# A change to a kernel

A Trainium2 kernel in raw Bass. Each change is traced through the code before it is run; then its result is given, and at the end why.

## The inputs

From the reference program:

~~~python
kernel_name = 'mk_xattn_ffn_d1_seqx_r4_c6ec25'
~~~

The reference program's inputs, by name, type and shape:

~~~text
x: float32 [16, 128, 256]
ctx_1024: float32 [16, 128, 256]
L0_xattn_wqg: float32 [256]
L0_xattn_bqg: float32 [256]
L0_xattn_wkg: float32 [256]
L0_xattn_bkg: float32 [256]
L0_xattn_wvg: float32 [256]
L0_xattn_bvg: float32 [256]
L0_xattn_wql: float32 [256]
L0_xattn_bql: float32 [256]
L0_xattn_wkl: float32 [256]
L0_xattn_bkl: float32 [256]
L0_xattn_wvl: float32 [256]
L0_xattn_bvl: float32 [256]
L0_xattn_wp: float32 [256]
L0_xattn_bp: float32 [256]
L0_ffn_gate_w: float32 [256, 8]
L0_ffn_w1: float32 [8, 256, 1024]
L0_ffn_b1: float32 [8, 1024]
L0_ffn_w2: float32 [8, 1024, 256]
L0_ffn_b2: float32 [8, 256]
~~~

## The kernel

This version passes the check below. Parts that the changes do not touch are left out, as marked.

~~~python
from contextlib import ExitStack
import concourse.bass as bass
from concourse import mybir
ALU = mybir.AluOpType
ACT = mybir.ActivationFunctionType
AX = mybir.AxisListType
F32 = mybir.dt.float32
I32 = mybir.dt.int32
BF16 = mybir.dt.bfloat16
F16 = mybir.dt.float16
P = 128
EPS = 1e-5
BIG = 3.0e38
def after(eng, sem, value):
    if not isinstance(value, int) or value > 0:
        eng.wait_ge(sem, value)
def run_steps(eng, first, last, steady_from, steady_to, step):
    for i in range(first, steady_from):
        step(i, i)
    pairs = (steady_to - steady_from) // 2
    with eng.Fori(0, pairs) as pair:
        for u in range(2):
            step(pair * 2 + (steady_from + u), steady_from + u)
    for i in range(steady_from + 2 * pairs, last):
        step(i, i)
def xattn_moe_kernel(nc, x, ctx_in, wqg, bqg, wkg, bkg, wvg, bvg, wql, bql, wkl, bkl, wvl, bvl, wp, bp,
                     gate_w, w1, b1, w2, b2, out):
    T, _, D = x.shape
    E, _, F = w1.shape
    C = D // P
    FC = F // P
    NH = 4
    HD = D // NH
    TOKENS = T * P
    NB = 2 * TOKENS // P + E - 1
    ROWS = TOKENS + P
    SCALE = float(D) ** -0.5
    GROUPS = 4
    TG = T // GROUPS
    xn_dram = nc.dram_tensor("xn_rows", (ROWS, D + E), F32, kind="Internal").ap()
    acc_dram = nc.dram_tensor("acc_rows", (ROWS, D), F32, kind="Internal").ap()
    out_rows = out.rearrange("b s d -> (b s) d")
    with ExitStack() as ctx:
        def sb(name, shape, dt=F32):
            return ctx.enter_context(nc.sbuf_tensor(name, shape, dt))
        def sem(name):
            return ctx.enter_context(nc.semaphore(name))
        W1 = sb("W1", [P, E, C, F])
        W2 = sb("W2", [P, E, FC, D])
        X = sb("X", [P, T, D])
        XW = X[:, :, :].rearrange("p t d -> p (t d)")\
            .rearrange("p (n c f) -> p n c f", n=2, c=C)
        CX = sb("CX", [P, 2, NH, 2, HD])
        def carver(whole):
            used = [0]
            def piece(*shape):
                n = 1
                for s in shape:
                    n *= s
                a = whole[:, used[0]:used[0] + n]
                used[0] += n
                names = "abcd"[:len(shape)]
                return a.rearrange(f"p ({' '.join(names)}) -> p {' '.join(names)}", **dict(zip(names, shape)))
            return piece
        shared = sb("shared", [P, 30 * D])
        att = carver(shared)
        rout = carver(shared)
        exs = carver(shared)
        QW = att(2, D)
        QB = att(2, D)
        KW = att(2, D)
        KB = att(2, D)
        BP = att(D)
        ident = sb("ident", [P, P])
        ones = sb("ones", [P, P], BF16)
        notri = sb("notri", [P, P], BF16)
        vrows = sb("vrows", [NH * 2 + C, P])
        vcols = sb("vcols", [P, NH * 2 + C])
        b2rows = sb("b2rows", [E, D])
# ... lines 80 to 82 left out
        b1T = sb("b1T", [P, E * FC])
        GW = sb("GW", [P, C, E])
        half = sb("half", [P, 1])
# ... lines 86 to 95 left out
        rsum = sb("rsum", [P, 2, 4])
        rinv = sb("rinv", [P, 2, 4])
        rw = sb("rw", [P, 2, 4])
        aT = att(C, P)
        vT = att(2, NH, P)
        xn = sb("xn", [P, 2, D])
        xnT = sb("xnT", [P, C, P])
# ... lines 103 to 138 left out
        V = rout(2 * T * NB // 2)[:, :].bitcast(F16).rearrange("p (t b) -> p t b", b=NB)
# ... lines 140 to 143 left out
        gix = sb("gix", [P, 2], I32)
        six = sb("six", [P, 2], I32)
        XG = exs(2, D + E)
        XT = exs(2, C, P)
        hb = exs(FC, P)
        hT = exs(2, FC, P)
        Y = exs(2, D)
        B2 = sb("B2", [3, E, D], BF16)
        ones3 = sb("ones3", [3, P], BF16)
        ps = [ctx.enter_context(nc.psum_tensor(f"bank{n}", [P, 512], F32)) for n in range(8)]
# ... lines 154 to 159 left out
        pMisc = ps[6][:, T * E:3 * T * E]
        pTok = ps[7][:, 0:NB]
        pHT = [[ps[2 * n + m][:, :].rearrange("p (c n) -> p c n", n=P) for m in range(2)] for n in range(2)]
        pY = [ps[4][:, 0:D], ps[5][:, 0:D]]
        pGT = ps[6][:, 0:D].rearrange("p (c n) -> p c n", c=C)
        x_in = [sem(f"x_in{g}") for g in range(GROUPS)]
        c_in = [sem(f"c_in{n}") for n in range(2)]
        kc_in, qc_in, bp_in, v_in, w_in = sem("kc_in"), sem("qc_in"), sem("bp_in"), sem("v_in"), sem("w_in")
# ... lines 168 to 174 left out
        made = sem("made")
        zeroed = sem("zeroed")
        kscaled = sem("kscaled")
        vtr, vcopied = sem("vtr"), sem("vcopied")
        st1a, st1, rsa, rs_ok = sem("st1a"), sem("st1"), sem("rsa"), sem("rs_ok")
        qmul, q_ok, kmul, k_ok, xb_ok = sem("qmul"), sem("q_ok"), sem("kmul"), sem("k_ok"), sem("xb_ok")
        s_ok, max_ok, exp_ok, inv_ok, rw_ok, pr_ok = (sem("s_ok"), sem("max_ok"), sem("exp_ok"), sem("inv_ok"),
                                                      sem("rw_ok"), sem("pr_ok"))
# ... lines 183 to 191 left out
        comb_mul, comb_ok, comb_out, v_ok = sem("comb_mul"), sem("comb_ok"), sem("comb_out"), sem("v_ok")
        gix_ok, six_ok = sem("gix_ok"), sem("six_ok")
        xg_ok = [sem(f"xg_ok{n}") for n in range(2)]
        got_w = sem("got_w")
        gt_ok, gts_ok, h_ok, hb_ok, gelu_ok, y_ok, ys_ok, added = (
            sem("gt_ok"), sem("gts_ok"), sem("h_ok"), sem("hb_ok"), sem("gelu_ok"), sem("y_ok"), sem("ys_ok"),
            sem("added"))
        MADE = 14
        RS_FIRST = -3
        A_FIRST, A_LAST = -4, T + 4
        A_FROM, A_TO = 4, T - 4
        B_LAST = NB + 2
        B_FROM, B_TO = 3, NB - 2
        B_TO -= (B_TO - B_FROM) % 2
        assert (A_TO - A_FROM) % 2 == 0
        def tile_on(i):
            return not isinstance(i, int) or 0 <= i < T
        def block_on(i):
            return not isinstance(i, int) or 0 <= i < NB
        def group_loaded(eng, sems, t):
            if isinstance(t, int):
                eng.wait_ge(sems[t // TG], 16)
            else:
                for s in sems:
                    eng.wait_ge(s, 16)
        block = ctx.enter_context(nc.Block())
        @block.sync
        def _(sp):
            def load_group(dst, src, g, s):
                sp.dma_start(dst[:, g * TG:(g + 1) * TG, :],
                             src[g * TG:(g + 1) * TG].rearrange("t p d -> p t d")).then_inc(s, 16)
            def load_ctx(t, n):
                for r in range(2):
                    sp.dma_start(CX[:, n, :, r, :], ctx_in[bass.ds(t, 1)].rearrange("a p (h e) -> p (a h) e", e=HD))\
                      .then_inc(c_in[n], 16)
# ... lines 227 to 236 left out
            sp.wait_ge(zeroed, 1)
            sp.dma_start(xn_dram[TOKENS:ROWS, :], pr.rearrange("p n a d -> p (n a d)")[:, 0:D + E]).then_inc(zero_out, 16)
            sp.dma_start(acc_dram[TOKENS:ROWS, :], pr[:, 0].rearrange("p a d -> p (a d)")).then_inc(zero_out, 16)
            def tiles(i, u):
                t = i + 4
                if tile_on(t) and not (isinstance(t, int) and t < 2):
                    sp.wait_ge(k_ok, t - 1)
                    sp.wait_ge(ct_ok, t - 1)
                    load_ctx(t, u % 2)
                t = i - 1
                if tile_on(t):
                    sp.wait_ge(x1_ok, t + 1)
                    sp.dma_start(acc_dram[bass.ds(t * P, P), :], X[:, bass.ds(t, 1), :].rearrange("p a d -> p (a d)"))\
                      .then_inc(x1_out, 16)
                t, n = i - 2, u % 2
                if tile_on(t):
                    sp.wait_ge(xn_ok, t + 1)
                    sp.dma_start(xn_dram[bass.ds(t * P, P), 0:D], xn[:, n, :]).then_inc(xn_out[n], 16)
                j = i
                if tile_on(j):
                    sp.dma_start(W1[:, :, :, :].rearrange("p e c f -> p (e c) f")[:, bass.ds(j, 1), :]
                                 .rearrange("p a f -> p (a f)"),
                                 w1.rearrange("e (c p) f -> (e c) p f", p=P)[bass.ds(j, 1)]
                                 .rearrange("a p f -> p (a f)")).then_inc(w_in, 16)
                    sp.dma_start(W2[:, :, :, :].rearrange("p e (h c) d -> p (e h) c d", h=2)[:, bass.ds(j, 1)]
                                 .rearrange("p a c d -> p (a c) d"),
                                 w2.rearrange("e (h c p) d -> (e h) p c d", h=2, p=P)[bass.ds(j, 1)]
                                 .rearrange("a p c d -> p (a c) d")).then_inc(w_in, 16)
            run_steps(sp, -2, T + 2, A_FROM, A_TO, tiles)
            sp.wait_ge(comb_ok, 1)
            sp.dma_start(xn_dram[0:TOKENS, D:D + E].rearrange("(t p) e -> p t e", p=P), comb).then_inc(comb_out, 16)
            sp.wait_ge(expert_ok, 1)
            sp.wait_ge(x1_out, 16 * T)
            sp.wait_ge(w_in, 16 * 2 * T)
            def stage(b, n):
                if block_on(b):
                    e = sp.value_load(expert[0:1, bass.ds(b, 1)], min_val=0, max_val=E - 1)
                    after(sp, h_ok, 2 * (b - 1))
                    if isinstance(b, int) and b == 1:
                        sp.wait_ge(xg_ok[0], 16)
                    sp.dma_start(XW[:, n], W1[:, bass.ds(e, 1)].rearrange("p a c f -> p (a c) f"))\
                      .then_inc(w1s_in[n], 16)
            run_steps(sp, 0, NB, B_FROM, B_TO, lambda i, u: stage(i, u % 2))
            TH = TG // 2
            sp.wait_ge(added, 16 * NB)
            for g in range(2 * GROUPS):
                rows = slice(g * TH * P, (g + 1) * TH * P)
                sp.dma_start(X[:, g * TH:(g + 1) * TH, :], acc_dram[rows, :].rearrange("(t p) d -> p t d", p=P))\
                  .then_inc(acc_in[g], 16)
            sp.wait_ge(res_out, 16 * 2 * GROUPS)
        @block.gpsimd
        def _(pool):
# ... lines 289 to 291 left out
            pool.memset(pr, 0.0).then_inc(zeroed, 1)
            pool.memset(half[:, :], -0.5).then_inc(made, 1)
            pool.memset(eps[:, :], EPS).then_inc(made, 1)
            pool.memset(ident[:, :], 0.0).then_inc(made, 1)
            pool.memset(ones[:, :], 1.0).then_inc(made, 1)
            pool.wait_ge(made, 4)
            pool.affine_select(out=ident[:, :], in_=ident[:, :], compare_op=ALU.not_equal, fill=1.0, base=0,
                               pattern=[[-1, P]], channel_multiplier=1).then_inc(made, 1)
            pool.memset(notri[:, :], 0.0).then_inc(zeroed, 1)
            pool.wait_ge(zeroed, 2)
            pool.affine_select(out=notri[:, :], in_=notri[:, :], compare_op=ALU.is_ge, fill=-1.0, base=-1,
                               pattern=[[1, P]], channel_multiplier=-1).then_inc(made, 1)
            pool.iota(iotaB128[:, :], pattern=[[P, NB]], base=0, channel_multiplier=0,
                      allow_small_or_imprecise_dtypes=True).then_inc(made, 1)
            pool.iota(iotaE[:, :], pattern=[[1, E]], base=-E, channel_multiplier=0,
                      allow_small_or_imprecise_dtypes=True).then_inc(made, 1)
            pool.iota(iotaB[:, :], pattern=[[1, NB]], base=0, channel_multiplier=0,
                      allow_small_or_imprecise_dtypes=True).then_inc(made, 1)
            pool.iota(iotaR[:, :], pattern=[[1, P]], base=0, channel_multiplier=0,
                      allow_small_or_imprecise_dtypes=True).then_inc(made, 1)
            pool.iota(tokid[:, :], pattern=[[P, T]], base=-TOKENS, channel_multiplier=1,
                      allow_small_or_imprecise_dtypes=True).then_inc(made, 1)
            pool.iota(slotno[:, :], pattern=[[0, 1]], base=0, channel_multiplier=1,
                      allow_small_or_imprecise_dtypes=True).then_inc(made, 1)
# ... lines 316 to 320 left out
            def attention(i, u):
# ... lines 322 to 338 left out
                if tile_on(t):
# ... lines 340 to 343 left out
                    pool.tensor_tensor(k[:, n].rearrange("p g (h e) -> p g h e", e=HD), c,
                                       KW.rearrange("p g (h e) -> p g h e", e=HD), ALU.mult).then_inc(kmul, 1)
                    pool.wait_ge(kmul, t + 1)
                    pool.tensor_tensor(k[:, n], k[:, n], KB[:, :, :], ALU.add).then_inc(k_ok, 1)
                t = i
                if tile_on(t):
                    xt = X[:, bass.ds(t, 1), :].rearrange("p a d -> p (a d)")
                    pool.wait_ge(q_ok, t + 1)
                    pool.wait_ge(bp_in, 16)
                    pool.tensor_tensor(xt, xt, BP[:, :], ALU.add).then_inc(xb_ok, 1)
            run_steps(pool, A_FIRST, A_LAST, A_FROM, A_TO, attention)
            def by_expert(a):
                return a.rearrange("p (t o) -> p t o", o=1).broadcast_to([P, T, E])
            pool.wait_ge(w_ok, 2)
            pool.tensor_tensor(comb, mk[0], by_expert(wk2[:, 0, :]), ALU.mult).then_inc(comb_mul, 1)
            pool.tensor_tensor(combB, mk[1], by_expert(wk2[:, 1, :]), ALU.mult).then_inc(comb_mul, 1)
            pool.wait_ge(comb_mul, 2)
            pool.tensor_tensor(comb, comb, combB, ALU.add).then_inc(comb_ok, 1)
            for n in range(2):
                pool.wait_ge(ohb_ok, 1)
# ... lines 364 to 369 left out
            pool.wait_ge(xn_out[0], 16 * (T // 2))
            def experts(i, u):
                b, n = i + 2, u % 2
                if block_on(b):
                    after(pool, xg_ok[n], 8 * (b - n))
                    pool.tensor_copy(gix[:, n:n + 1], row_of[:, bass.ds(b, 1)]).then_inc(gix_ok, 1)
                    pool.wait_ge(xn_out[1], 16 * (T // 2))
                    pool.wait_ge(gix_ok, b + 1)
                    after(pool, gt_ok, b - 1)
                    after(pool, got_w, b - 1)
                    pool.sem_inc(waited_pool, 1)
                    pool.indirect_dma_start(out=XG[:, n, :], out_offset=None, in_=xn_dram,
                                            in_offset=bass.IndirectOffsetOnAxis(ap=gix[:, n:n + 1], axis=0))\
                        .then_inc(xg_ok[n], 16)
                b, n = i - 2, u % 2
                if block_on(b):
                    after(pool, added, 16 * b)
                    pool.tensor_copy(six[:, n:n + 1], row_of[:, bass.ds(b, 1)]).then_inc(six_ok, 1)
                    pool.wait_ge(x1_out, 16 * T)
                    pool.wait_ge(six_ok, b + 1)
                    pool.wait_ge(ys_ok, b + 1)
                    pool.sem_inc(waited_pool, 1)
                    pool.indirect_dma_start(out=acc_dram,
                                            out_offset=bass.IndirectOffsetOnAxis(ap=six[:, n:n + 1], axis=0),
                                            in_=Y[:, n, :], in_offset=None, compute_op=ALU.add,
                                            bounds_check=ROWS - 1, oob_is_err=True).then_inc(added, 16)
            run_steps(pool, -2, B_LAST, B_FROM, B_TO, experts)
        @block.scalar
        def _(act):
            for r, (wv, bv) in enumerate(((wvg, bvg), (wvl, bvl))):
                for m, src in enumerate((wv, bv)):
                    act.dma_start(vrows[m * NH:(m + 1) * NH, r * HD:(r + 1) * HD], src.rearrange("(h e) -> h e", e=HD))\
                       .then_inc(v_in, 16)
            act.dma_start(vrows[2 * NH:2 * NH + C, :], wp.rearrange("(c p) -> c p", p=P)).then_inc(v_in, 16)
            act.dma_start(b1rows[:, :], b1.rearrange("e (c p) -> (e c) p", p=P)).then_inc(v_in, 16)
            act.dma_start(GW[:, :, :], gate_w.rearrange("(c p) e -> p c e", p=P)).then_inc(v_in, 16)
            act.dma_start(b2rows[:, :], b2).then_inc(b2_in, 16)
            act.wait_ge(vtr, 2)
            act.activation(vcols[:, :], pMisc[:, 0:2 * NH + C], ACT.Copy).then_inc(vcopied, 1)
            act.activation(b1T[:, :], pMisc[:, 64:64 + E * FC], ACT.Copy).then_inc(vcopied, 1)
            act.wait_ge(vcopied, 2)
            act.activation(vcols[:, 2 * NH:], vcols[:, 2 * NH:], ACT.Copy, scale=2.0).then_inc(vcopied, 1)
            def attention(i, u):
                t = i - 1
                if tile_on(t):
                    act.wait_ge(at_ok, t + 1)
                    after(act, o_ok, t)
                    act.activation(aT, pAT, ACT.Copy).then_inc(as_ok, 1)
                t, n = i, u % 2
                if tile_on(t):
                    act.wait_ge(max_ok, t + 1)
                    after(act, pr_ok, t - 1)
                    for a in range(4):
                        act.activation(ex[:, n, a, :], pS[n][:, a // 2, a % 2, :], ACT.Exp, bias=nmax[:, n, a:a + 1],
                                       accum_out=rsum[:, n, a:a + 1]).then_inc(exp_ok, 1)
                t = i - 3
                if tile_on(t):
                    act.wait_ge(xt_ok, t + 1)
                    after(act, l_ok, t)
                    act.activation(xnT[:, :, :], pXT, ACT.Copy).then_inc(xts_ok, 1)
                t, n = i + 1, (u + 1) % 2
                if tile_on(t):
                    act.wait_ge(ct_ok, t + 1)
                    after(act, o_ok, t - 1)
                    for h in range(NH):
                        act.activation(vT[:, n, h, :], pCT[n][:, h, :], ACT.Identity,
                                       bias=vcols[:, NH + h:NH + h + 1], scale=vcols[:, h:h + 1]).then_inc(vt_ok, 1)
            run_steps(act, A_FIRST, A_LAST, A_FROM, A_TO, attention)
            act.wait_ge(b2_cut, 5)
            for r in range(3):
                act.dma_start(B2[r:r + 1, :, :], b2part[:, r, :]).then_inc(b2_placed, 16)
            act.wait_ge(gap_ok, 1)
            act.activation(ew, sel, ACT.Exp).then_inc(gate_exp, 1)
            def experts(i, u):
                b, n = i, u % 2
                if block_on(b):
                    after(act, y_ok, b - 1)
                    for m in range(2):
                        act.wait_ge(hb_ok, 2 * b + (m + 1))
                        act.activation(hT[:, n, 4 * m:4 * m + 4, :], hb[:, 4 * m:4 * m + 4, :], ACT.Gelu)\
                           .then_inc(gelu_ok, 1)
            run_steps(act, 0, B_LAST, B_FROM, B_TO, experts)
            TH = TG // 2
            for g in range(2 * GROUPS):
                rows = slice(g * TH * P, (g + 1) * TH * P)
                act.wait_ge(acc_in[g], 16)
                act.dma_start(out_rows[rows, :].rearrange("(t p) d -> p t d", p=P), X[:, g * TH:(g + 1) * TH, :])\
                   .then_inc(res_out, 16)
        @block.vector
        def _(dve):
            dve.wait_ge(kc_in, 16 * 4)
            dve.tensor_scalar(KW[:, :, :], KW[:, :, :], SCALE, None, ALU.mult).then_inc(kscaled, 1)
            dve.tensor_scalar(KB[:, :, :], KB[:, :, :], SCALE, None, ALU.mult).then_inc(kscaled, 1)
            def attention(i, u):
                t, n = i, u % 2
# ... lines 465 to 505 left out
                if tile_on(t):
                    dve.wait_ge(inv_ok, t + 1)
                    dve.wait_ge(vcopied, 3)
                    dve.tensor_tensor(rw[:, n, :].rearrange("p (c g) -> p c g", c=C),
                                      rinv[:, n, :].rearrange("p (c g) -> p c g", c=C),
                                      vcols[:, 2 * NH:].rearrange("p (c o) -> p c o", o=1).broadcast_to([P, C, 2]),
                                      ALU.mult).then_inc(rw_ok, 1)
                    dve.wait_ge(rw_ok, t + 1)
                    after(dve, at_ok, t - 1)
                    dve.wait_ge(zero_out, 32)
                    dve.tensor_tensor(pr[:, n], ex[:, n],
                                      rw[:, n, :].rearrange("p (a b) -> p a b", b=1).broadcast_to([P, 4, HD]),
                                      ALU.mult).then_inc(pr_ok, 1)
                t, n = i - 1, u % 2
                if tile_on(t):
                    xt = X[:, bass.ds(t, 1), :].rearrange("p a d -> p (a d)")
                    dve.wait_ge(xb_ok, t + 1)
                    dve.wait_ge(o_ok, t + 1)
                    dve.tensor_tensor(xt, pO, xt, ALU.add).then_inc(x1_ok, 1)
                    dve.wait_ge(x1_ok, t + 1)
                    after(dve, st2, t)
# ... lines 527 to 530 left out
                    after(dve, rsa, t + (1 - RS_FIRST))
                    dve.sem_inc(waited_dve, 1)
                    dve.bn_aggr(mv[:, n, 1, :], st6[:, 1, :]).then_inc(st2, 1)
            run_steps(dve, A_FIRST, A_LAST, A_FROM, A_TO, attention)
            dve.wait_ge(b2_in, 16)
            cuts = [0]
            def cut(ins):
                ins.then_inc(b2_cut, 1)
                cuts[0] += 1
                dve.wait_ge(b2_cut, cuts[0])
# ... lines 541 to 546 left out
            def chain(ins):
                ins.then_inc(route, 1)
                steps[0] += 1
                dve.wait_ge(route, steps[0])
            def over_e(a):
                return a.rearrange("p (t o) -> p t o", o=1).broadcast_to([P, T, E])
# ... lines 553 to 601 left out
            for h in range(N2 // 4):
                dve.tensor_tensor(ohR[:, 4 * h:4 * h + 4, :],
                                  iotaR[:, :].rearrange("p (o s) -> p o s", o=1).broadcast_to([P, 4, P]),
                                  slots[:, 4 * h:4 * h + 4].broadcast_to([P, 4, P]), ALU.is_equal).then_inc(ohr_ok, 1)
                if h == 1:
                    chain(dve.tensor_tensor(cmpb, iotaB128[:, :].rearrange("p (b o) -> p b o", o=1)
# ... lines 608 to 610 left out
                    chain(dve.tensor_reduce(ebf[:, :], cmpb, AX.X, ALU.add))
                    dve.tensor_scalar(expert[:, :], ebf[:, :], float(E - 1), None, ALU.min).then_inc(expert_ok, 1)
            dve.wait_ge(table_mm, N2)
            chain(dve.tensor_scalar(tv[:, :], pTok, 0.0, slotno[:, 0:1], ALU.is_ge, ALU.mult))
            dve.scalar_tensor_tensor(out=row_of[:, :], in0=pTok, scalar=float(TOKENS), in1=tv[:, :],
                                     op0=ALU.add, op1=ALU.add).then_inc(tok_ok, 1)
            dve.wait_ge(tok_ok, 1)
            dve.wait_ge(expert_ok, 1)
            def experts(i, u):
                b, n = i + 1, (u + 1) % 2
                if block_on(b):
                    dve.wait_ge(gt_ok, b + 1)
                    after(dve, h_ok, 2 * (b - 1))
                    dve.tensor_copy(XT[:, n], pGT).then_inc(gts_ok, 1)
                b, n = i, u % 2
                if block_on(b):
                    e = dve.value_load(expert[0:1, bass.ds(b, 1)], min_val=0, max_val=E - 1)
                    after(dve, ys_ok, b - 1)
                    dve.wait_ge(xg_ok[n], 8 * (b + 2 - n))
                    dve.tensor_copy(w_of[:, n:n + 1], XG[:, n, bass.ds(e + D, 1)]).then_inc(got_w, 1)
                    for m in range(2):
                        dve.wait_ge(h_ok, 2 * b + (m + 1))
                        after(dve, gelu_ok, 2 * b + (m - 1) if not isinstance(b, int) else 2 * b + m - 1)
                        dve.tensor_tensor(hb[:, 4 * m:4 * m + 4, :], pHT[n][m],
                                          b1T[:, bass.ds(e * FC + 4 * m, 4)].rearrange("p (c o) -> p c o", o=1)
                                          .broadcast_to([P, 4, P]), ALU.add).then_inc(hb_ok, 1)
                b, n = i - 1, (u - 1) % 2
                if block_on(b):
                    dve.wait_ge(y_ok, b + 1)
                    after(dve, added, 16 * (b - 1))
                    dve.wait_ge(got_w, b + 1)
                    dve.tensor_scalar(Y[:, n, :], pY[n], w_of[:, n:n + 1], None, ALU.mult).then_inc(ys_ok, 1)
            run_steps(dve, -1, B_LAST, B_FROM, B_TO, experts)
        @block.tensor
        def _(pe):
            pe.wait_ge(made, MADE)
            pe.wait_ge(v_in, 16 * 7)
            pe.transpose(pMisc[:, 0:2 * NH + C], vrows[:, :], ident[0:2 * NH + C, 0:2 * NH + C]).then_inc(vtr, 1)
            pe.transpose(pMisc[:, 64:64 + E * FC], b1rows[:, :], ident[0:E * FC, 0:E * FC]).then_inc(vtr, 1)
            def attention(i, u):
                t, n = i + 1, (u + 1) % 2
# ... lines 652 to 678 left out
                if tile_on(t):
# ... lines 680 to 682 left out
                    for h in range(NH):
                        mm = pe.matmul(pO[:, h * HD:(h + 1) * HD], vT[:, n, h, :],
                                       aT[:, h // 2, (h % 2) * HD:(h % 2 + 1) * HD], start=True, stop=True)
                    mm.then_inc(o_ok, 1)
                t = i - 4
                if tile_on(t):
                    pe.wait_ge(xts_ok, t + 1)
                    for c in range(C):
                        mm = pe.matmul(pL[:, bass.ds(t, 1), :].rearrange("p a e -> p (a e)"), xnT[:, c, :], GW[:, c, :],
                                       start=(c == 0), stop=(c == C - 1))
                    mm.then_inc(l_ok, 1)
                t, n = i, u % 2
                if tile_on(t):
                    pe.wait_ge(pr_ok, t + 1)
                    after(pe, as_ok, t)
                    for c in range(C):
                        mm = pe.transpose(pAT[:, c, :], pr[:, n, 2 * c:2 * c + 2, :].rearrange("p g e -> p (g e)"),
                                          ident[:, :])
                    mm.then_inc(at_ok, 1)
            run_steps(pe, A_FIRST, A_LAST, A_FROM, A_TO, attention)
            pe.wait_ge(mask_ok, 1)
            pe.matmul(pMisc[:, 0:T * E], notri[:, :], chosen[:, :], start=True, stop=True)
            pe.matmul(pMisc[:, T * E:2 * T * E], ones[:, :], chosen[:, :], start=True, stop=True).then_inc(rank_ok, 1)
            for t in range(2 * T):
                pe.wait_ge(ohr_ok, t // 4 + 1)
                pe.wait_ge(v_ok, t // T + 1)
                pe.matmul(pTok, ohR[:, t, :], V[:, t, :], start=(t == 0), stop=(t == 2 * T - 1)).then_inc(table_mm, 1)
            pe.wait_ge(w_in, 16 * 2 * T)
            pe.wait_ge(b2_placed, 16 * 3)
            pe.wait_ge(expert_ok, 1)
            def experts(i, u):
                b, n = i + 1, (u + 1) % 2
                if block_on(b):
                    pe.wait_ge(xg_ok[n], 8 * (b + 2 - n))
                    after(pe, gts_ok, b)
                    for c in range(C):
                        mm = pe.transpose(pGT[:, c, :], XG[:, n, c * P:(c + 1) * P], ident[:, :])
                    mm.then_inc(gt_ok, 1)
                b, n = i, u % 2
                if block_on(b):
                    pe.wait_ge(w1s_in[n], 8 * (b + 2 - n))
                    pe.wait_ge(gts_ok, b + 1)
                    after(pe, hb_ok, 2 * (b - 1))
                    for m in range(2):
                        for f in range(4 * m, 4 * m + 4):
                            for c in range(C):
                                mm = pe.matmul(pHT[n][m][:, f % 4, :], XW[:, n, c, f * P:(f + 1) * P], XT[:, n, c, :],
                                               start=(c == 0), stop=(c == C - 1))
                        mm.then_inc(h_ok, 1)
                b, n = i - 1, (u - 1) % 2
                if block_on(b):
                    e = pe.value_load(expert[0:1, bass.ds(b, 1)], min_val=0, max_val=E - 1)
                    pe.wait_ge(gelu_ok, 2 * (b + 1))
                    after(pe, ys_ok, b - 1)
                    for f in range(FC):
                        pe.matmul(pY[n], hT[:, n, f, :], W2[:, bass.ds(e, 1), f, :].rearrange("p a d -> p (a d)"),
                                  start=(f == 0), stop=False)
                    pe.matmul(pY[n], ones3[:, :], B2[:, bass.ds(e, 1), :].rearrange("p a d -> p (a d)"),
                              start=False, stop=True).then_inc(y_ok, 1)
            run_steps(pe, -1, B_LAST, B_FROM, B_TO, experts)
_INS = ["x", "ctx_1024", "L0_xattn_wqg", "L0_xattn_bqg", "L0_xattn_wkg", "L0_xattn_bkg", "L0_xattn_wvg", "L0_xattn_bvg",
        "L0_xattn_wql", "L0_xattn_bql", "L0_xattn_wkl", "L0_xattn_bkl", "L0_xattn_wvl", "L0_xattn_bvl", "L0_xattn_wp",
        "L0_xattn_bp", "L0_ffn_gate_w", "L0_ffn_w1", "L0_ffn_b1", "L0_ffn_w2", "L0_ffn_b2"]
def kernel(**inputs):
# ... lines 747 to 752 left out
    for name in _INS:
        a = _np.ascontiguousarray(inputs[name])
        arrays[f"in_{name}"] = a
        args.append(nc.dram_tensor(f"in_{name}", a.shape, _mybir.dt.from_np(a.dtype), kind="ExternalInput").ap())
    args.append(nc.dram_tensor("out_0", inputs["x"].shape, _mybir.dt.float32, kind="ExternalOutput").ap())
# ... lines 758 to 761 left out
~~~

## The check

Each version is built for the chip and then run in the instruction-level simulator with its race detector on. The run must end, and the outputs must be finite and agree with the reference within bounds. A version can fail by a data race, a semaphore race, a deadlock, NaN or inf, wrong values, a read of memory that it has not written, or a refusal by the build. The simulator fills memory that was never written with NaN and refuses most reads of bytes that still belong to an earlier tile.

## Change 1, to the kernel above

~~~diff
--- before.py
+++ after.py
@@ -14,14 +14,16 @@
 def after(eng, sem, value):
     if not isinstance(value, int) or value > 0:
         eng.wait_ge(sem, value)
-def run_steps(eng, first, last, steady_from, steady_to, step):
-    for i in range(first, steady_from):
-        step(i, i)
-    pairs = (steady_to - steady_from) // 2
-    with eng.Fori(0, pairs) as pair:
-        for u in range(2):
-            step(pair * 2 + (steady_from + u), steady_from + u)
-    for i in range(steady_from + 2 * pairs, last):
+def run_steps(eng, first, last, steady, step):
+    i = first
+    for begin, end in steady:
+        for i in range(i, begin):
+            step(i, i)
+        with eng.Fori(0, (end - begin) // 2) as pair:
+            for u in (begin, begin + 1):
+                step(pair * 2 + u, u)
+        i = end
+    for i in range(i, last):
         step(i, i)
 def xattn_moe_kernel(nc, x, ctx_in, wqg, bqg, wkg, bkg, wvg, bvg, wql, bql, wkl, bkl, wvl, bvl, wp, bp,
                      gate_w, w1, b1, w2, b2, out):
@@ -35,6 +37,8 @@
     NB = 2 * TOKENS // P + E - 1
     ROWS = TOKENS + P
     SCALE = float(D) ** -0.5
+    XSCALE = 256.0
+    WSCALE = 2.0 ** 14
     GROUPS = 4
     TG = T // GROUPS
     xn_dram = nc.dram_tensor("xn_rows", (ROWS, D + E), F32, kind="Internal").ap()
@@ -45,11 +49,18 @@
             return ctx.enter_context(nc.sbuf_tensor(name, shape, dt))
         def sem(name):
             return ctx.enter_context(nc.semaphore(name))
-        W1 = sb("W1", [P, E, C, F])
+        W1 = sb("W1", [P, E, C, 2, F], F16)
         W2 = sb("W2", [P, E, FC, D])
+        W1in = W2[:, :, :, :].rearrange("p e c d -> p e (c d)")\
+            .rearrange("p e (c f) -> p e c f", f=F)
+        w1sq = sb("w1sq", [P, E, C])
+        w1sum = sb("w1sum", [P, E])
+        w1pow2 = sb("w1pow2", [P, E])
+        w1scale = sb("w1scale", [P, E])
+        h_unscale = sb("h_unscale", [P, E])
         X = sb("X", [P, T, D])
-        XW = X[:, :, :].rearrange("p t d -> p (t d)")\
-            .rearrange("p (n c f) -> p n c f", n=2, c=C)
+        XW = X[:, :, :].rearrange("p t d -> p (t d)").bitcast(F16)\
+            .rearrange("p (n c r f) -> p n c r f", n=2, c=C, r=2)
         CX = sb("CX", [P, 2, NH, 2, HD])
         def carver(whole):
             used = [0]
@@ -73,6 +84,7 @@
         BP = att(D)
         ident = sb("ident", [P, P])
         ones = sb("ones", [P, P], BF16)
+        ones32 = sb("ones32", [P, P])
         notri = sb("notri", [P, P], BF16)
         vrows = sb("vrows", [NH * 2 + C, P])
         vcols = sb("vcols", [P, NH * 2 + C])
@@ -96,6 +108,7 @@
         rsum = sb("rsum", [P, 2, 4])
         rinv = sb("rinv", [P, 2, 4])
         rw = sb("rw", [P, 2, 4])
+        squares = att(F // 2)[:, :].bitcast(BF16)
         aT = att(C, P)
         vT = att(2, NH, P)
         xn = sb("xn", [P, 2, D])
@@ -144,7 +157,7 @@
         gix = sb("gix", [P, 2], I32)
         six = sb("six", [P, 2], I32)
         XG = exs(2, D + E)
-        XT = exs(2, C, P)
+        XT = exs(2 * C * P)[:, :].bitcast(F16).rearrange("p (n r c t) -> p n r c t", n=2, r=2, c=C)
         hb = exs(FC, P)
         hT = exs(2, FC, P)
         Y = exs(2, D)
@@ -176,6 +189,10 @@
         zeroed = sem("zeroed")
         kscaled = sem("kscaled")
         vtr, vcopied = sem("vtr"), sem("vcopied")
+        w1_in = [sem(f"w1_in{e}") for e in range(E)]
+        sq_ok, sqsum_ok, wsum_ok, wpow_ok, scale_step, scale_ok = (
+            sem("sq_ok"), sem("sqsum_ok"), sem("wsum_ok"), sem("wpow_ok"), sem("scale_step"), sem("scale_ok"))
+        high_ok, low_ok = sem("high_ok"), sem("low_ok")
         st1a, st1, rsa, rs_ok = sem("st1a"), sem("st1"), sem("rsa"), sem("rs_ok")
         qmul, q_ok, kmul, k_ok, xb_ok = sem("qmul"), sem("q_ok"), sem("kmul"), sem("k_ok"), sem("xb_ok")
         s_ok, max_ok, exp_ok, inv_ok, rw_ok, pr_ok = (sem("s_ok"), sem("max_ok"), sem("exp_ok"), sem("inv_ok"),
@@ -192,20 +209,27 @@
         comb_mul, comb_ok, comb_out, v_ok = sem("comb_mul"), sem("comb_ok"), sem("comb_out"), sem("v_ok")
         gix_ok, six_ok = sem("gix_ok"), sem("six_ok")
         xg_ok = [sem(f"xg_ok{n}") for n in range(2)]
-        got_w = sem("got_w")
+        got_w, xh_ok = sem("got_w"), sem("xh_ok")
         gt_ok, gts_ok, h_ok, hb_ok, gelu_ok, y_ok, ys_ok, added = (
             sem("gt_ok"), sem("gts_ok"), sem("h_ok"), sem("hb_ok"), sem("gelu_ok"), sem("y_ok"), sem("ys_ok"),
             sem("added"))
-        MADE = 14
+        MADE = 15
         RS_FIRST = -3
         A_FIRST, A_LAST = -4, T + 4
-        A_FROM, A_TO = 4, T - 4
+        STEADY = ((4, T // 2), (T // 2, T - 4))
         B_LAST = NB + 2
         B_FROM, B_TO = 3, NB - 2
         B_TO -= (B_TO - B_FROM) % 2
-        assert (A_TO - A_FROM) % 2 == 0
+        B_STEADY = ((B_FROM, B_TO),)
         def tile_on(i):
             return not isinstance(i, int) or 0 <= i < T
+        def squares_on(u):
+            return 0 <= u < E
+        def cut_on(u):
+            return E <= u < 2 * E
+        def w1_loaded(eng, e):
+            for s in ([w1_in[e]] if isinstance(e, int) else w1_in):
+                eng.wait_ge(s, 16)
         def block_on(i):
             return not isinstance(i, int) or 0 <= i < NB
         def group_loaded(eng, sems, t):
@@ -252,31 +276,28 @@
                 if tile_on(t):
                     sp.wait_ge(xn_ok, t + 1)
                     sp.dma_start(xn_dram[bass.ds(t * P, P), 0:D], xn[:, n, :]).then_inc(xn_out[n], 16)
-                j = i
-                if tile_on(j):
-                    sp.dma_start(W1[:, :, :, :].rearrange("p e c f -> p (e c) f")[:, bass.ds(j, 1), :]
-                                 .rearrange("p a f -> p (a f)"),
-                                 w1.rearrange("e (c p) f -> (e c) p f", p=P)[bass.ds(j, 1)]
-                                 .rearrange("a p f -> p (a f)")).then_inc(w_in, 16)
-                    sp.dma_start(W2[:, :, :, :].rearrange("p e (h c) d -> p (e h) c d", h=2)[:, bass.ds(j, 1)]
-                                 .rearrange("p a c d -> p (a c) d"),
-                                 w2.rearrange("e (h c p) d -> (e h) p c d", h=2, p=P)[bass.ds(j, 1)]
-                                 .rearrange("a p c d -> p (a c) d")).then_inc(w_in, 16)
-            run_steps(sp, -2, T + 2, A_FROM, A_TO, tiles)
+                e = i + 4
+                if isinstance(e, int) and 0 <= e < E:
+                    sp.dma_start(W1in[:, e], w1[e].rearrange("(c p) f -> p c f", p=P)).then_inc(w1_in[e], 16)
+                e = i - 12
+                if isinstance(e, int) and 0 <= e < E:
+                    sp.wait_ge(low_ok, C * (e + 1))
+                    sp.dma_start(W2[:, e], w2[e].rearrange("(c p) d -> p c d", p=P)).then_inc(w_in, 16)
+            run_steps(sp, -4, T + 4, STEADY, tiles)
             sp.wait_ge(comb_ok, 1)
             sp.dma_start(xn_dram[0:TOKENS, D:D + E].rearrange("(t p) e -> p t e", p=P), comb).then_inc(comb_out, 16)
             sp.wait_ge(expert_ok, 1)
             sp.wait_ge(x1_out, 16 * T)
-            sp.wait_ge(w_in, 16 * 2 * T)
+            sp.wait_ge(low_ok, C * E)
             def stage(b, n):
                 if block_on(b):
                     e = sp.value_load(expert[0:1, bass.ds(b, 1)], min_val=0, max_val=E - 1)
                     after(sp, h_ok, 2 * (b - 1))
                     if isinstance(b, int) and b == 1:
                         sp.wait_ge(xg_ok[0], 16)
-                    sp.dma_start(XW[:, n], W1[:, bass.ds(e, 1)].rearrange("p a c f -> p (a c) f"))\
+                    sp.dma_start(XW[:, n], W1[:, bass.ds(e, 1)].rearrange("p a c r f -> p (a c) r f"))\
                       .then_inc(w1s_in[n], 16)
-            run_steps(sp, 0, NB, B_FROM, B_TO, lambda i, u: stage(i, u % 2))
+            run_steps(sp, 0, NB, B_STEADY, lambda i, u: stage(i, u % 2))
             TH = TG // 2
             sp.wait_ge(added, 16 * NB)
             for g in range(2 * GROUPS):
@@ -294,7 +315,8 @@
             pool.memset(eps[:, :], EPS).then_inc(made, 1)
             pool.memset(ident[:, :], 0.0).then_inc(made, 1)
             pool.memset(ones[:, :], 1.0).then_inc(made, 1)
-            pool.wait_ge(made, 4)
+            pool.memset(ones32[:, :], 1.0).then_inc(made, 1)
+            pool.wait_ge(made, 5)
             pool.affine_select(out=ident[:, :], in_=ident[:, :], compare_op=ALU.not_equal, fill=1.0, base=0,
                                pattern=[[-1, P]], channel_multiplier=1).then_inc(made, 1)
             pool.memset(notri[:, :], 0.0).then_inc(zeroed, 1)
@@ -345,13 +367,17 @@
                                        KW.rearrange("p g (h e) -> p g h e", e=HD), ALU.mult).then_inc(kmul, 1)
                     pool.wait_ge(kmul, t + 1)
                     pool.tensor_tensor(k[:, n], k[:, n], KB[:, :, :], ALU.add).then_inc(k_ok, 1)
+                if u == E:
+                    pool.wait_ge(wsum_ok, 1)
+                    pool.tensor_tensor(w1pow2[:, :], w1sum[:, :], half[:, :].broadcast_to([P, E]), ALU.pow)\
+                        .then_inc(wpow_ok, 1)
                 t = i
                 if tile_on(t):
                     xt = X[:, bass.ds(t, 1), :].rearrange("p a d -> p (a d)")
                     pool.wait_ge(q_ok, t + 1)
                     pool.wait_ge(bp_in, 16)
                     pool.tensor_tensor(xt, xt, BP[:, :], ALU.add).then_inc(xb_ok, 1)
-            run_steps(pool, A_FIRST, A_LAST, A_FROM, A_TO, attention)
+            run_steps(pool, A_FIRST, A_LAST, STEADY, attention)
             def by_expert(a):
                 return a.rearrange("p (t o) -> p t o", o=1).broadcast_to([P, T, E])
             pool.wait_ge(w_ok, 2)
@@ -393,7 +419,7 @@
                                             out_offset=bass.IndirectOffsetOnAxis(ap=six[:, n:n + 1], axis=0),
                                             in_=Y[:, n, :], in_offset=None, compute_op=ALU.add,
                                             bounds_check=ROWS - 1, oob_is_err=True).then_inc(added, 16)
-            run_steps(pool, -2, B_LAST, B_FROM, B_TO, experts)
+            run_steps(pool, -2, B_LAST, B_STEADY, experts)
         @block.scalar
         def _(act):
             for r, (wv, bv) in enumerate(((wvg, bvg), (wvl, bvl))):
@@ -422,6 +448,19 @@
                     for a in range(4):
                         act.activation(ex[:, n, a, :], pS[n][:, a // 2, a % 2, :], ACT.Exp, bias=nmax[:, n, a:a + 1],
                                        accum_out=rsum[:, n, a:a + 1]).then_inc(exp_ok, 1)
+                if squares_on(u):
+                    w1_loaded(act, i)
+                    for c in range(C):
+                        after(act, sq_ok, C * i + c)
+                        act.activation(squares, W1in[:, bass.ds(i, 1), c, :].rearrange("p a f -> p (a f)"), ACT.Square,
+                                       accum_out=w1sq[:, bass.ds(i, 1), c]).then_inc(sq_ok, 1)
+                if cut_on(u):
+                    e = i - E
+                    act.wait_ge(scale_ok, 2)
+                    for c in range(C):
+                        act.activation(W1[:, bass.ds(e, 1), c, 0, :].rearrange("p a f -> p (a f)"),
+                                       W1in[:, bass.ds(e, 1), c, :].rearrange("p a f -> p (a f)"), ACT.Copy,
+                                       scale=w1scale[:, bass.ds(e, 1)]).then_inc(high_ok, 1)
                 t = i - 3
                 if tile_on(t):
                     act.wait_ge(xt_ok, t + 1)
@@ -434,13 +473,18 @@
                     for h in range(NH):
                         act.activation(vT[:, n, h, :], pCT[n][:, h, :], ACT.Identity,
                                        bias=vcols[:, NH + h:NH + h + 1], scale=vcols[:, h:h + 1]).then_inc(vt_ok, 1)
-            run_steps(act, A_FIRST, A_LAST, A_FROM, A_TO, attention)
+            run_steps(act, A_FIRST, A_LAST, STEADY, attention)
             act.wait_ge(b2_cut, 5)
             for r in range(3):
                 act.dma_start(B2[r:r + 1, :, :], b2part[:, r, :]).then_inc(b2_placed, 16)
             act.wait_ge(gap_ok, 1)
             act.activation(ew, sel, ACT.Exp).then_inc(gate_exp, 1)
             def experts(i, u):
+                b, n = i + 1, (u + 1) % 2
+                if block_on(b):
+                    act.wait_ge(gt_ok, b + 1)
+                    after(act, h_ok, 2 * (b - 1))
+                    act.activation(XT[:, n, 0], pGT, ACT.Copy, scale=XSCALE).then_inc(xh_ok, 1)
                 b, n = i, u % 2
                 if block_on(b):
                     after(act, y_ok, b - 1)
@@ -448,7 +492,7 @@
                         act.wait_ge(hb_ok, 2 * b + (m + 1))
                         act.activation(hT[:, n, 4 * m:4 * m + 4, :], hb[:, 4 * m:4 * m + 4, :], ACT.Gelu)\
                            .then_inc(gelu_ok, 1)
-            run_steps(act, 0, B_LAST, B_FROM, B_TO, experts)
+            run_steps(act, -1, B_LAST, B_STEADY, experts)
             TH = TG // 2
             for g in range(2 * GROUPS):
                 rows = slice(g * TH * P, (g + 1) * TH * P)
@@ -516,6 +560,11 @@
                     dve.tensor_tensor(pr[:, n], ex[:, n],
                                       rw[:, n, :].rearrange("p (a b) -> p a b", b=1).broadcast_to([P, 4, HD]),
                                       ALU.mult).then_inc(pr_ok, 1)
+                if u == E:
+                    dve.wait_ge(sqsum_ok, 1)
+                    sq = pMisc[:, 0:E * C].rearrange("p (e c) -> p e c", c=C)
+                    dve.scalar_tensor_tensor(out=w1sum[:, :], in0=sq[:, :, 0], scalar=1e-30, in1=sq[:, :, 1],
+                                             op0=ALU.max, op1=ALU.add).then_inc(wsum_ok, 1)
                 t, n = i - 1, u % 2
                 if tile_on(t):
                     xt = X[:, bass.ds(t, 1), :].rearrange("p a d -> p (a d)")
@@ -531,7 +580,26 @@
                     after(dve, rsa, t + (1 - RS_FIRST))
                     dve.sem_inc(waited_dve, 1)
                     dve.bn_aggr(mv[:, n, 1, :], st6[:, 1, :]).then_inc(st2, 1)
-            run_steps(dve, A_FIRST, A_LAST, A_FROM, A_TO, attention)
+                if u == E:
+                    dve.wait_ge(wpow_ok, 1)
+                    power, undone = w1pow2[:, :].bitcast(I32), h_unscale[:, :].bitcast(I32)
+                    dve.tensor_scalar(power, power, 0x7F800000, None, ALU.bitwise_and).then_inc(scale_step, 1)
+                    dve.wait_ge(scale_step, 1)
+                    dve.tensor_scalar(undone, power, -1.0, float(0x7F000000), ALU.mult, ALU.add).then_inc(scale_step, 1)
+                    dve.tensor_scalar(w1scale[:, :], w1pow2[:, :], WSCALE, None, ALU.mult).then_inc(scale_ok, 1)
+                    dve.wait_ge(scale_step, 2)
+                    dve.tensor_scalar(h_unscale[:, :], h_unscale[:, :], 1.0 / (WSCALE * XSCALE), None, ALU.mult)\
+                       .then_inc(scale_ok, 1)
+                if cut_on(u):
+                    e = i - E
+                    for c in range(C):
+                        dve.wait_ge(high_ok, C * e + (c + 1))
+                        dve.scalar_tensor_tensor(out=W1[:, bass.ds(e, 1), c, 1, :].rearrange("p a f -> p (a f)"),
+                                                 in0=W1in[:, bass.ds(e, 1), c, :].rearrange("p a f -> p (a f)"),
+                                                 scalar=w1scale[:, bass.ds(e, 1)],
+                                                 in1=W1[:, bass.ds(e, 1), c, 0, :].rearrange("p a f -> p (a f)"),
+                                                 op0=ALU.mult, op1=ALU.subtract).then_inc(low_ok, 1)
+            run_steps(dve, A_FIRST, A_LAST, STEADY, attention)
             dve.wait_ge(b2_in, 16)
             cuts = [0]
             def cut(ins):
@@ -619,9 +687,10 @@
             def experts(i, u):
                 b, n = i + 1, (u + 1) % 2
                 if block_on(b):
-                    dve.wait_ge(gt_ok, b + 1)
+                    dve.wait_ge(xh_ok, b + 1)
                     after(dve, h_ok, 2 * (b - 1))
-                    dve.tensor_copy(XT[:, n], pGT).then_inc(gts_ok, 1)
+                    dve.scalar_tensor_tensor(out=XT[:, n, 1], in0=pGT, scalar=XSCALE, in1=XT[:, n, 0],
+                                             op0=ALU.mult, op1=ALU.subtract).then_inc(gts_ok, 1)
                 b, n = i, u % 2
                 if block_on(b):
                     e = dve.value_load(expert[0:1, bass.ds(b, 1)], min_val=0, max_val=E - 1)
@@ -631,16 +700,18 @@
                     for m in range(2):
                         dve.wait_ge(h_ok, 2 * b + (m + 1))
                         after(dve, gelu_ok, 2 * b + (m - 1) if not isinstance(b, int) else 2 * b + m - 1)
-                        dve.tensor_tensor(hb[:, 4 * m:4 * m + 4, :], pHT[n][m],
-                                          b1T[:, bass.ds(e * FC + 4 * m, 4)].rearrange("p (c o) -> p c o", o=1)
-                                          .broadcast_to([P, 4, P]), ALU.add).then_inc(hb_ok, 1)
+                        dve.scalar_tensor_tensor(out=hb[:, 4 * m:4 * m + 4, :], in0=pHT[n][m],
+                                                 scalar=h_unscale[:, bass.ds(e, 1)],
+                                                 in1=b1T[:, bass.ds(e * FC + 4 * m, 4)]
+                                                 .rearrange("p (c o) -> p c o", o=1).broadcast_to([P, 4, P]),
+                                                 op0=ALU.mult, op1=ALU.add).then_inc(hb_ok, 1)
                 b, n = i - 1, (u - 1) % 2
                 if block_on(b):
                     dve.wait_ge(y_ok, b + 1)
                     after(dve, added, 16 * (b - 1))
                     dve.wait_ge(got_w, b + 1)
                     dve.tensor_scalar(Y[:, n, :], pY[n], w_of[:, n:n + 1], None, ALU.mult).then_inc(ys_ok, 1)
-            run_steps(dve, -1, B_LAST, B_FROM, B_TO, experts)
+            run_steps(dve, -1, B_LAST, B_STEADY, experts)
         @block.tensor
         def _(pe):
             pe.wait_ge(made, MADE)
@@ -691,6 +762,10 @@
                         mm = pe.matmul(pL[:, bass.ds(t, 1), :].rearrange("p a e -> p (a e)"), xnT[:, c, :], GW[:, c, :],
                                        start=(c == 0), stop=(c == C - 1))
                     mm.then_inc(l_ok, 1)
+                if u == E:
+                    pe.wait_ge(sq_ok, C * E)
+                    pe.matmul(pMisc[:, 0:E * C], ones32[:, :], w1sq[:, :, :].rearrange("p e c -> p (e c)"),
+                              start=True, stop=True).then_inc(sqsum_ok, 1)
                 t, n = i, u % 2
                 if tile_on(t):
                     pe.wait_ge(pr_ok, t + 1)
@@ -699,7 +774,7 @@
                         mm = pe.transpose(pAT[:, c, :], pr[:, n, 2 * c:2 * c + 2, :].rearrange("p g e -> p (g e)"),
                                           ident[:, :])
                     mm.then_inc(at_ok, 1)
-            run_steps(pe, A_FIRST, A_LAST, A_FROM, A_TO, attention)
+            run_steps(pe, A_FIRST, A_LAST, STEADY, attention)
             pe.wait_ge(mask_ok, 1)
             pe.matmul(pMisc[:, 0:T * E], notri[:, :], chosen[:, :], start=True, stop=True)
             pe.matmul(pMisc[:, T * E:2 * T * E], ones[:, :], chosen[:, :], start=True, stop=True).then_inc(rank_ok, 1)
@@ -707,7 +782,7 @@
                 pe.wait_ge(ohr_ok, t // 4 + 1)
                 pe.wait_ge(v_ok, t // T + 1)
                 pe.matmul(pTok, ohR[:, t, :], V[:, t, :], start=(t == 0), stop=(t == 2 * T - 1)).then_inc(table_mm, 1)
-            pe.wait_ge(w_in, 16 * 2 * T)
+            pe.wait_ge(w_in, 16 * E)
             pe.wait_ge(b2_placed, 16 * 3)
             pe.wait_ge(expert_ok, 1)
             def experts(i, u):
@@ -726,8 +801,10 @@
                     for m in range(2):
                         for f in range(4 * m, 4 * m + 4):
                             for c in range(C):
-                                mm = pe.matmul(pHT[n][m][:, f % 4, :], XW[:, n, c, f * P:(f + 1) * P], XT[:, n, c, :],
-                                               start=(c == 0), stop=(c == C - 1))
+                                for w, x in ((0, 0), (0, 1), (1, 0)):
+                                    mm = pe.matmul(pHT[n][m][:, f % 4, :], XW[:, n, c, w, f * P:(f + 1) * P],
+                                                   XT[:, n, x, c, :], start=(c == 0 and w == 0 and x == 0),
+                                                   stop=(c == C - 1 and w == 1))
                         mm.then_inc(h_ok, 1)
                 b, n = i - 1, (u - 1) % 2
                 if block_on(b):
@@ -739,7 +816,7 @@
                                   start=(f == 0), stop=False)
                     pe.matmul(pY[n], ones3[:, :], B2[:, bass.ds(e, 1), :].rearrange("p a d -> p (a d)"),
                               start=False, stop=True).then_inc(y_ok, 1)
-            run_steps(pe, -1, B_LAST, B_FROM, B_TO, experts)
+            run_steps(pe, -1, B_LAST, B_STEADY, experts)
 _INS = ["x", "ctx_1024", "L0_xattn_wqg", "L0_xattn_bqg", "L0_xattn_wkg", "L0_xattn_bkg", "L0_xattn_wvg", "L0_xattn_bvg",
         "L0_xattn_wql", "L0_xattn_bql", "L0_xattn_wkl", "L0_xattn_bkl", "L0_xattn_wvl", "L0_xattn_bvl", "L0_xattn_wp",
         "L0_xattn_bp", "L0_ffn_gate_w", "L0_ffn_w1", "L0_ffn_b1", "L0_ffn_w2", "L0_ffn_b2"]
~~~

### Trace

1. Hunks in order.
- `run_steps` takes a tuple of steady ranges. Each gets its own `Fori` whose body is emitted for `u in (begin, begin + 1)`.
- New constants `XSCALE` and `WSCALE`. `W1` becomes F16 `[P, E, C, 2, F]`, and `W1in` aliases `W2`. `w1sq`, `w1sum`, `w1pow2`, `w1scale`, `h_unscale`, `ones32` and `squares` are added. `XW` and `XT` become F16 pairs.
- New semaphores: `w1_in[e]`, `sq_ok`, `sqsum_ok`, `wsum_ok`, `wpow_ok`, `scale_step`, `scale_ok`, `high_ok`, `low_ok`, `xh_ok`. `MADE` becomes 15. `STEADY` and the predicates `squares_on`, `cut_on` are added.
- SP: loads to `W1in` at `e = i + 4`, loads to `W2` at `e = i - 12`, range -4 to T+4.
- Pool: memset of `ones32`, and a `pow` under `u == E`.
- ACT: squares, high-part cuts, and the high half of `XT`.
- DVE: `w1sum` from `pMisc` under `u == E`, the scale chain under `u == E`, low-part cuts, low half of `XT`, `h_unscale`.
- PE: a `ones32` matmul into `pMisc` (bank 6) under `u == E`, and three matmuls per product.

2. Sizes. The index `h // 2` into `aT` with `C` chunks gives C = 2, D = 256. `4 * m:4 * m + 4` for two m gives FC = 8, F = 1024. The old load walked `(e c)` over T tiles, so T = E*C = 2E. `pMisc = ps[6][:, T*E:3*T*E]` must fit 512 columns and `e = i - 12` reaches 7 at i = 19, so E = 8, T = 16. `STEADY` is therefore ((4, 8), (8, 12)).

3. Space. `W1` held 8*2*1024*4 = 65,536 bytes per partition and now holds 8*2*2*1024*2, the same. `XW` covers 2*2*2*1024 = 8,192 F16 elements, exactly the 16 KiB of `X`. `XT` keeps its bytes. Growth outside the carved buffer is `ones32` at 512 bytes and about 192 bytes of small tiles. The `att` carve grows by 512 floats; its full list is partly left out (lines 86 to 95, 103 to 138), so its total cannot be formed.

4. `MADE`. One memset with `made` is added, 14 + 1 = 15. The wait before the first select counts `half`, `eps`, `ident`, `ones`, `ones32` = 5. These agree.

5. Does the load schedule lose a load? SP steps -4 to 3 issue `W1in` e = 0 to 7, all peeled with integer i. `load_ctx` for t < 2 is still excluded. Steps 12 to 19 issue `W2` e = 0 to 7 after `low_ok >= C * (e + 1)`. DVE cuts e at step e + 8, so e = 0 is cut at step 8 and e = 7 at step 15. `high_ok` precedes each low cut, so both readers of `W1in[:, e]` are finished before `W2[:, e]` is overwritten. Closed by that wait.

6. Squares. Steps 0 to 3 are peeled and 4 to 7 form the first `Fori` with u = 4, 5, so `squares_on(u)` is true on each. At i = 7, c = 1 the count reaches 16. `after(act, sq_ok, C * i + c)` orders the rewrite of `squares`. Loop iterations wait for all of `w1_in`, whose loads were issued in peeled steps. Correct.

7. Cuts. The second `Fori` has begin 8, end 12, hence u = 8, 9, and i = 8, 9, 10, 11. `cut_on(u)` is true on all, and the peeled 12 to 15 follow. Eight cuts, e = 0 to 7. Correct.

8. Now the one-time blocks: do they execute once? They are guarded by `if u == E`, with E = 8. The body of the second `Fori` is emitted for u = 8 and u = 9, and the range has (12 - 8) // 2 = 2 pairs. The guard is decided in Python at emission time and does not involve `pair`. The block is inside the hardware loop, in the u = 8 half, so it runs at pair = 0 (i = 8) and again at pair = 1 (i = 10).

9. First execution, i = 8. PE waits `sq_ok >= 16`, writes `pMisc[:, 0:16]`, `sqsum_ok` = 1. DVE waits 1, writes `w1sum`, `wsum_ok` = 1. Pool waits 1, writes `w1pow2`, `wpow_ok` = 1. DVE masks it, waits `scale_step` 1, writes `w1scale` and `h_unscale`, `scale_ok` = 2. ACT then cuts with `scale_ok >= 2`. This trip is sound. Is there a cycle in it? ACT blocks at step 8 before `xnT` and `vT`, but the DVE chain needs `o_ok` 8 and `xb_ok` 8, from PE step 8 before its new matmul and Pool step 7. No cycle shows in the printed lines; the attention waits are partly left out.

10. Second execution, i = 10, with the same constants. PE issues the matmul into `pMisc[:, 0:16]` again and raises `sqsum_ok` to 2. DVE executes `dve.wait_ge(sqsum_ok, 1)`, already true since i = 8, and reads `pMisc`. DVE reaches it after `pr(10)`, which depends on scores PE makes before this matmul. The matmul itself increments only `sqsum_ok`, and nothing printed makes DVE wait for value 2. So PE write and DVE read of one bank are unordered. The Trainium skill's PSUM page requires two engines on one bank and quadrant to be kept apart by semaphores.

11. Other pairs at i = 10. Pool passes `wsum_ok >= 1` at once and reads `w1sum` while DVE may be rewriting it. Pool writes `w1pow2`, while DVE passes `wpow_ok >= 1` at once and masks `w1pow2` in place. DVE's `wait_ge(scale_step, 1)` and `(scale_step, 2)` are also stale, so the in-place steps on `power` and `h_unscale` run with no wait between write and read. The Vector engine page says that the DRAIN after each op does not make a read after write on the same engine safe.

12. `w1scale` too: ACT at i = 10 reads `w1scale[:, bass.ds(e, 1)]` under `scale_ok >= 2`, true since i = 8, while DVE rewrites `w1scale` in its second pass. DVE's second scale chain waits for nothing ACT does in that cut. Does rewriting equal values excuse it? No: the accesses remain unordered, and unmasked powers could be read.

13. Could bank 6 at i = 8 fault first? PE's next `pL` write comes after the tile-8 `pO` matmuls. Whether these wait for `x1_ok`, which DVE raises after the `w1sum` read, is in lines 680 to 682, left out. Nothing is rested on it.

14. Experts. ACT writes `XT[:, n, 0]` on `gt_ok`, DVE waits `xh_ok` and then reads `pGT`, so the two readers do not overlap; `gts_ok` comes last. The three products open with (0, 0, c = 0) and close with w = 1, one group per f. The F16 writes go to SBUF. Sound.

15. Weighing. The duplicated `u == E` block is certain from the emission. Its waits do not scale with the trip, so at i = 10 accesses to `pMisc`, `w1sum`, `w1pow2` and `w1scale` have no order. The later waits still pass, so a hang is not expected, and the increments come from one engine in order. Wrong values are only a schedule's consequence. The forecast is a data race in the second trip of the second steady loop.

Verdict before the run: it fails with a data race (chance of passing: 7 in 100).

### Result

The version was refused by the build.

~~~text
AssertionError: scalar_tensor_tensor: in0 and in1 cannot both be in PSUM; an instruction reads at most one non-scalar input from PSUM (copy one to SBUF first)
  line 502, in xattn_moe_kernel: @block.vector
  line 602, in _: run_steps(dve, A_FIRST, A_LAST, STEADY, attention)
  line 24, in run_steps: step(pair * 2 + u, u)
  line 566, in attention: dve.scalar_tensor_tensor(out=w1sum[:, :], in0=sq[:, :, 0], scalar=1e-30, in1=sq[:, :, 1],
~~~

## Trying a fix

Line 566, the `scalar_tensor_tensor` that writes `w1sum`, names `sq[:, :, 0]` as `in0` and `sq[:, :, 1]` as `in1`. Both are views of `pMisc`, a slice of `ps[6]`, and a Vector instruction reads at most one tensor from PSUM. The change added this instruction. The other new instructions of this kind mix `pGT` or `pHT` with SBUF, or read SBUF only. The cure needs one PSUM input; letting PE add the C chunk sums in one accumulation group needs no extra SBUF handoff. Line 24 of the message is the `Fori` body, which is also where steps 8 to 12 place a second fault: `u == E` repeats at i = 10, while its waits count one pass. Beginning the second loop at `T // 2 + 2` peels steps 8 and 9, so that block is issued once.

~~~diff
--- before.py
+++ after.py
@@ -217,5 +217,5 @@
         RS_FIRST = -3
         A_FIRST, A_LAST = -4, T + 4
-        STEADY = ((4, T // 2), (T // 2, T - 4))
+        STEADY = ((4, T // 2), (T // 2 + 2, T - 4))
         B_LAST = NB + 2
         B_FROM, B_TO = 3, NB - 2
@@ -563,7 +563,5 @@
                 if u == E:
                     dve.wait_ge(sqsum_ok, 1)
-                    sq = pMisc[:, 0:E * C].rearrange("p (e c) -> p e c", c=C)
-                    dve.scalar_tensor_tensor(out=w1sum[:, :], in0=sq[:, :, 0], scalar=1e-30, in1=sq[:, :, 1],
-                                             op0=ALU.max, op1=ALU.add).then_inc(wsum_ok, 1)
+                    dve.tensor_scalar(w1sum[:, :], pMisc[:, 0:E], 1e-30, None, ALU.max).then_inc(wsum_ok, 1)
                 t, n = i - 1, u % 2
                 if tile_on(t):
@@ -765,6 +763,7 @@
                 if u == E:
                     pe.wait_ge(sq_ok, C * E)
-                    pe.matmul(pMisc[:, 0:E * C], ones32[:, :], w1sq[:, :, :].rearrange("p e c -> p (e c)"),
-                              start=True, stop=True).then_inc(sqsum_ok, 1)
+                    for c in range(C):
+                        mm = pe.matmul(pMisc[:, 0:E], ones32[:, :], w1sq[:, :, c], start=(c == 0), stop=(c == C - 1))
+                    mm.then_inc(sqsum_ok, 1)
                 t, n = i, u % 2
                 if tile_on(t):
~~~

DVE now reads one PSUM tensor, and the last of PE's two matmuls raises `sqsum_ok` once. Steps 8 and 9 are peeled, the loop covers 10 and 11, and all eight cuts remain. The `w1sq` operand becomes strided, and `start` clears bits in bank 6, but each `pL` group there is already closed. The left-out waits around `pO` and the build checks after line 566, including all of the tensor block, remain the main risks. Chance of passing: 77 in 100.

The patched version passed the check.

The pass confirms that the build accepts the single PSUM input and that nothing else failed in the check; the patched version was not run on a chip. The patch cures the refusal and keeps the change, but leaves one pair of steps in the second `Fori`. All three hunks ran together, so the repeated pass at i = 10 was never simulated, nor the peeling alone. Copying one chunk's sums to SBUF, with a wait, would also remove this refusal; that was not run.

## Why change 1 failed

The deciding rule is that a Vector instruction may take at most one tensor input from PSUM; the Trainium skill's PSUM page has this limit. Before the change, the printed DVE instructions kept it: `pO` was paired with `xt`, `pTok` with `tv`, and `pHT[n][m]` with `b1T`, each second tensor in SBUF. The build stops while it emits the instruction, so nothing is simulated.

On a chip. The build refuses this version, so no program exists and nothing reaches a chip.

The trace in hindsight. Step 9 went wrong. It says "DVE waits 1, writes `w1sum`" and "This trip is sound", having followed semaphores without asking where `in0` and `in1` live. Step 1 had even listed this instruction as `w1sum` from `pMisc`. Step 14 looked at the experts' new instructions without testing their operands. They are legal, because `pGT` is paired with `XT[:, n, 0]` and `pHT[n][m]` with `b1T`, both in SBUF.

The repetition and the missing order of steps 8 and 10 to 12 follow from the code. The message's traceback confirms that the `u == E` block was emitted inside the `Fori` body, but its second trip was not run, and the patched version removes it. Step 15 forecast a race in the run and did not weigh a refusal by the build.

To carry over. When a change adds a two-input Vector instruction, trace each tensor input through its views to its memory before tracing semaphores; two tensor inputs in PSUM, whether slices of one tensor or of two, are refused at build time, ahead of any race, the `MATCH_VALUE_LOAD` pairs that the PSUM page exempts apart.
